# A change to a kernel

A Trainium2 kernel in raw Bass. Each change is traced through the code before it is run; then its result is given, and at the end why.

## The inputs

From the reference program:

~~~python
kernel_name = 'mk_xattn_ffn_d2_seqx_r8_b82d88'
~~~

The reference program's inputs, by name, type and shape:

~~~text
x: float32 [1, 1024, 128]
ctx_1024: float32 [1, 6404, 128]
L0_xattn_ln_m_g: float32 [128]
L0_xattn_ln_m_b: float32 [128]
L0_xattn_ln_l_g: float32 [128]
L0_xattn_ln_l_b: float32 [128]
L0_xattn_Wq: float32 [128, 1024]
L0_xattn_Wkv: float32 [128, 2048]
L0_xattn_Wout: float32 [1024, 128]
L0_ffn_controller: float32 [128, 32, 4]
L0_ffn_f1: float32 [128, 32, 4, 32]
L0_ffn_bias: float32 [32, 4, 32]
L0_ffn_f2: float32 [32, 4, 32, 128]
L1_xattn_w_cq: float32 [128]
L1_xattn_b_cq: float32 []
L1_xattn_w_c: float32 [128]
L1_xattn_b_c: float32 []
L1_xattn_w_q: float32 [128]
L1_xattn_b_q: float32 []
L1_xattn_W_l: float32 [128, 512]
L1_xattn_b_l: float32 [128]
L1_ffn_Wc: float32 [128, 32, 4]
L1_ffn_bc: float32 [32, 4]
L1_ffn_W1: float32 [32, 4, 128, 32]
L1_ffn_b1: float32 [32, 4, 32]
L1_ffn_W2: float32 [32, 4, 128, 32]
L1_ffn_b2: float32 [32, 4, 128]
~~~

## The kernel

This version passes the check below. Parts that the changes do not touch are left out, as marked.

~~~python
from contextlib import ExitStack
import concourse.bass as bass
from concourse import mybir
F32 = mybir.dt.float32
F16 = mybir.dt.float16
BF16 = mybir.dt.bfloat16
ALU = mybir.AluOpType
ACT = mybir.ActivationFunctionType
AX = mybir.AxisListType
P = 128
TOKENS, CONTEXT, D = 1024, 6404, 128
TOKEN_TILES = TOKENS // P
CTX_TILES = CONTEXT // P
CTX_ROWS = CTX_TILES * P
TAIL = CONTEXT - CTX_ROWS
EPS = 1e-5
HEADS, DH = 16, 64
KEYS = CONTEXT + TOKENS
# ... lines 19 to 22 left out
BANK = 512
K_CHUNKS = -(-KEYS // BANK)
# ... lines 25 to 31 left out
REST_COL = MAX_CHUNKS * 2 * BANK
# ... lines 33 to 41 left out
class Steps:
    def __init__(self, engine, sem):
        self.engine, self.sem, self.count = engine, sem, 0
# ... lines 45 to 47 left out
    def link(self, instruction):
        self.done(instruction)
        self.engine.wait_ge(self.sem, self.count)
# ... lines 51 to 55 left out
    def sb(self, name, shape, dtype=F32):
        return self.enter_context(self.nc.sbuf_tensor(f"{self.name}_{name}", shape, dtype))
# ... lines 58 to 79 left out
def norm_moments(dve, steps, ns, lo, hi, n=P):
    st = ns.stats
    a, b, var, mean = (t[0:n, lo:hi] for t in (ns.a, ns.b, ns.var, ns.mean))
    steps.done(dve.tensor_tensor(a, st[0:n, lo:hi, 1], st[0:n, lo:hi, 4], op=ALU.add))
    steps.done(dve.tensor_tensor(b, st[0:n, lo:hi, 1], st[0:n, lo:hi, 4], op=ALU.subtract))
    steps.link(dve.tensor_tensor(var, st[0:n, lo:hi, 2], st[0:n, lo:hi, 5], op=ALU.add))
    steps.done(dve.tensor_scalar(mean, a, 0.5, None, ALU.mult))
    steps.done(dve.tensor_scalar(var, var, 1.0 / D, EPS, ALU.mult, ALU.add))
    steps.link(dve.tensor_tensor(b, b, b, op=ALU.mult))
    dve.scalar_tensor_tensor(var, b, 0.25, var, ALU.mult, ALU.add).then_inc(ns.var_ready, 1)
def norm_rstd(dve, steps, ns, lo, hi, turn, n=P):
    var, std, r, a = (t[0:n, lo:hi] for t in (ns.var, ns.std, ns.rstd, ns.a))
    dve.wait_ge(ns.std_ready, turn)
    steps.link(dve.reciprocal(r, std))
    steps.link(dve.tensor_tensor(a, r, r, op=ALU.mult))
    steps.link(dve.tensor_tensor(a, a, var, op=ALU.mult))
    steps.link(dve.tensor_scalar(a, a, -0.5, 1.5, ALU.mult, ALU.add))
    steps.link(dve.tensor_tensor(r, r, a, op=ALU.mult))
def norm_sqrt(act, ns, lo, hi, turn, n=P):
    act.wait_ge(ns.var_ready, turn)
    act.activation(ns.std[0:n, lo:hi], ns.var[0:n, lo:hi], ACT.Sqrt).then_inc(ns.std_ready, 1)
def normalize(dve, out, in_, ns, t, n=P):
    return dve.tensor_scalar(out, in_, ns.mean[0:n, t:t + 1], ns.rstd[0:n, t:t + 1], ALU.subtract, ALU.mult)
# ... lines 103 to 108 left out
def stage_prepare(nc, pers, A):
    sc = Scope(nc, "prep", pers.whole)
    with sc:
        ctx = sc.sb("ctx", [P, CTX_TILES, D])
        tail = sc.sb("tail", [TAIL, D])
        lat = sc.sb("lat", [P, TOKEN_TILES, D])
# ... lines 115 to 118 left out
        full = sc.sb("full", [P, NF, BANK])
# ... lines 120 to 132 left out
        X, kvh, kvl, ident = pers.X, pers.kvh, pers.kvl, pers.ident
        def tiles_of(c):
            return [t for t in range(4 * c, min(4 * c + 4, KEY_TILES))]
        def width(c):
            return min(BANK, KEYS - c * BANK)
        block = sc.enter_context(nc.Block())
        @block.sync
        def _(sp):
            sp.dma_start(X[:, :, :], A["x"][0].rearrange("(t p) d -> p t d", p=P)).then_inc(x_in, 16)
# ... lines 142 to 145 left out
            sp.dma_start(tail[:, :], A["ctx"][0, CTX_ROWS:CONTEXT, :]).then_inc(tail_in, 16)
        @block.scalar
        def _(act):
# ... lines 149 to 158 left out
            for r in range(2):
                act.activation(pers.wk_h[:, :, r, :], wkv[:, 0:1024].rearrange("p (h d) -> p h d", d=DH), ACT.Copy)\
                   .then_inc(w_high, 1)
                act.activation(pers.wq_h[:, :, r, :], wq[:, :].rearrange("p (h d) -> p h d", d=DH), ACT.Copy)\
                   .then_inc(w_high, 1)
            act.activation(pers.wv_h[:, :], wkv[:, 1024:2048], ACT.Copy).then_inc(w_high, 1)
            act.wait_ge(g_in, 64)
            for c in range(K_CHUNKS):
# ... lines 167 to 169 left out
                w = width(c)
# ... lines 171 to 179 left out
                for o0, o1, kind in parts:
                    g, b = gains[:, kind:kind + 1], gains[:, kind + 1:kind + 2]
                    last = act.activation(full[:, c % NF, o0:o1], T[c % NF][:, o0:o1], ACT.Identity, bias=b, scale=g)
                    if o1 == w:
                        last.then_inc(full_ready, 1)
                    last = act.activation(kvh[:, c * BANK + o0:c * BANK + o1], T[c % NF][:, o0:o1], ACT.Identity,
                                          bias=b, scale=g)
# ... lines 187 to 195 left out
        def _(dve):
            steps = Steps(dve, vec)
            dve.wait_ge(x_in, 16)
            for t in range(TOKEN_TILES):
                last = dve.bn_stats(nx.stats[:, t, :], X[:, t, :])
            steps.link(last)
            norm_moments(dve, steps, nx, 0, TOKEN_TILES)
            norm_rstd(dve, steps, nx, 0, TOKEN_TILES, 1)
            for t in range(TOKEN_TILES):
                last = normalize(dve, lat[:, t, :], X[:, t, :], nx, t)
            steps.link(last)
            for t in range(TOKEN_TILES):
                last = dve.bn_stats(nl.stats[:, t, :], lat[:, t, :])
            steps.link(last)
            norm_moments(dve, steps, nl, 0, TOKEN_TILES)
            norm_rstd(dve, steps, nl, 0, TOKEN_TILES, 1)
            for n in range(CL):
# ... lines 213 to 215 left out
                steps.link(last)
                norm_moments(dve, steps, nk, n * PER, (n + 1) * PER)
            dve.wait_ge(tail_in, 16)
            steps.link(dve.bn_stats(nk.stats[0:TAIL, CTX_TILES, :], tail[:, :]))
# ... lines 220 to 222 left out
            def low_parts(c):
                dve.wait_ge(full_ready, c + 1)
                dve.wait_ge(high_ready, c + 1)
                k = slice(c * BANK, c * BANK + width(c))
                dve.tensor_tensor(kvl[:, k], full[:, c % NF, 0:width(c)], kvh[:, k], op=ALU.subtract)\
# ... lines 228 to 261 left out
def stage_attention(nc, pers, A):
    sc = Scope(nc, "att", pers.whole)
    with sc:
# ... lines 265 to 271 left out
        scores16 = [sc.sb(f"scores16_{n}", [P, 2 * BANK], BF16) for n in range(2)]
        running = [sc.sb(f"running{n}", [P, 2 * BANK], BF16) for n in range(2)]
# ... lines 274 to 276 left out
        rden = sc.sb("rden", [P, TOKEN_TILES])
        zeros = sc.sb("zeros", [P, BANK], F16)
        warm = sc.sb("warm", [1, 1])
        S = [pers.banks[:, 2 * n:2 * n + 2, :].rearrange("p b q -> p (b q)") for n in range(2)]
        X = pers.banks[:, 4:6, :]
# ... lines 282 to 293 left out
        def kwidth(c):
            return min(BANK, KEYS - c * BANK)
        def bank(c):
            return S[c % 4 // 2][:, (c % 2) * BANK:(c % 2) * BANK + kwidth(c)]
        def group(g):
            return list(range(8 * g, min(8 * g + 8, KEY_TILES)))
        def projection_order(first):
            order = []
            for c in range(REST_STEPS):
                order += [("k", c)] + ([] if first else [("rest", c)])
            order += [("k", 4), ("k", 5)] + ([] if first else [("top", 0)])
# ... lines 305 to 310 left out
        def _(pe):
            def project_k(a, c, first):
                if c >= 4:
                    pe.wait_ge(k_split, a * K_CHUNKS + c - 3)
                elif not first:
                    pe.wait_ge(k_split, a * K_CHUNKS)
                    pe.wait_ge(exp_done, EXP0 + (a - 1) * KEY_TILES)
                r = kvh[:, c * BANK:c * BANK + kwidth(c)]
                rl = kvl[:, c * BANK:c * BANK + kwidth(c)]
# ... lines 320 to 324 left out
            def project_v(a, g):
# ... lines 326 to 331 left out
                for t in group(g):
                    n = TAIL if t == FULL_TILES else P
                    o = X[0:n, g % 2, (t % 8) * DH:(t % 8 + 1) * DH]
# ... lines 335 to 339 left out
            def project_q(a, i, first):
                if not first:
                    pe.wait_ge(top_placed, a)
                r = kvh[:, LATENT_COL + i * BANK:LATENT_COL + (i + 1) * BANK]
                rl = kvl[:, LATENT_COL + i * BANK:LATENT_COL + (i + 1) * BANK]
                wh = pers.wq_h[:, dyn(a), :, :].rearrange("p a r d -> p (a r d)")
                wl = pers.wq_l[:, dyn(a), :, :].rearrange("p a r d -> p (a r d)")
                pe.matmul(X[:, i, :], wh, r, start=True, stop=False)
                pe.matmul(X[:, i, :], wh, rl, start=False, stop=False)
                pe.matmul(X[:, i, :], wl, r, start=False, stop=True).then_inc(q_projected, 1)
            def project(a, first=False):
                for what, n in projection_order(first):
                    if what == "k":
                        project_k(a, n, first)
# ... lines 354 to 357 left out
                    elif what == "q":
                        project_q(a, n, first)
                    else:
                        project_v(a, n)
            def max_slot(m, j, c, slot, ready):
# ... lines 363 to 368 left out
                par = m % 2
                lhs = qc[:, dyn(par), dyn(j * P, P)].rearrange("p a q -> p (a q)")
                for i in range(2):
                    rhs = kc[:, dyn(par), (2 * c + i) * BANK:(2 * c + i + 1) * BANK].rearrange("p a q -> p (a q)")
                    last = pe.matmul(X[:, i, :], lhs, rhs, start=True, stop=True)
                last.then_inc(max_scored, 1)
            def rest_step(m, r):
# ... lines 376 to 379 left out
                par = m % 2
                for i in range(2):
                    j = 2 * r + i
                    lhs = qc[:, dyn(par), j * P:(j + 1) * P].rearrange("p a q -> p (a q)")
                    rhs = kc[:, dyn(par), REST_COL:KEYS].rearrange("p a q -> p (a q)")
                    last = pe.matmul(X[:, i, 0:REST], lhs, rhs, start=True, stop=True)
                last.then_inc(rest_scored, 1)
            def spread_top(m):
                pe.wait_ge(top_ready, m + 1)
                for j in range(TOKEN_TILES):
                    o = X[DH:P, j // 4, (j % 4) * P:(j % 4 + 1) * P]
                    last = pe.matmul(o, top[:, j:j + 1].to_broadcast([P, DH]), ident[:, :], start=True, stop=True)
                last.then_inc(top_spread, 1)
            def score(b, t, tile, after_projection):
                if after_projection is None:
                    pe.wait_ge(exp_done, EXP0 + b * KEY_TILES + tile - 1)
                elif after_projection:
                    pe.wait_ge(k_split, (b + 2) * K_CHUNKS)
                else:
                    pe.wait_ge(exp_done, EXP0 + b * KEY_TILES)
                par = b % 2
                st = S[t % 2]
                for lhs, rhs, start in ((kc, qc, True), (kd, qd, False)):
                    w = lhs[:, dyn(par), dyn(tile * P, P)].rearrange("p a q -> p (a q)")
                    for i in range(2):
                        r = rhs[:, dyn(par), i * BANK:(i + 1) * BANK].rearrange("p a q -> p (a q)")
                        last = pe.matmul(st[:, i * BANK:(i + 1) * BANK], w, r, start=start, stop=not start)
                last.then_inc(scored, 1)
            def wait_on_zeros():
                pe.matmul(O[:, 0, 0:DH], zeros[:, 0:P], zeros[:, 0:DH], start=False, stop=False, skip_group_check=True)
            def apply_high(b, t, tile, n=P):
                par = b % 2
                high = v[0:n, dyn(par), dyn(tile), 0:DH + 1].rearrange("p a t c -> p (a t c)")
                low = v[0:n, dyn(par), dyn(tile), DH + 1:VCOLS].rearrange("p a t c -> p (a t c)")
# ... lines 414 to 432 left out
            def attend(b, with_max):
# ... lines 434 to 439 left out
                score(b, 0, 0, with_max)
                score(b, 1, 1, with_max)
                def tile_step(t, tile, slot, ready):
# ... lines 443 to 446 left out
                    score(b, t, tile + 2, None)
# ... lines 448 to 452 left out
                for t in range(LOOP_TILES, KEY_TILES):
# ... lines 454 to 456 left out
                    if t + 2 < KEY_TILES:
                        score(b, t, t + 2, None)
            pe.wait_ge(constants, 5)
            project(0, first=True)
# ... lines 461 to 473 left out
        def _(act):
            def project(a, first=False):
                par = a % 2
                for what, n in projection_order(first):
                    if what == "k":
                        act.wait_ge(k_projected, a * K_CHUNKS + n + 1)
                        o = kc[:, dyn(par), n * BANK:n * BANK + kwidth(n)].rearrange("p a q -> p (a q)")
                        act.activation(o, bank(n), ACT.Copy).then_inc(k_high, 1)
                    elif what == "q":
                        act.wait_ge(q_projected, a * 2 + n + 1)
                        o = qc[:, dyn(par), n * BANK:(n + 1) * BANK].rearrange("p a q -> p (a q)")
                        act.activation(o, X[:, n, :], ACT.Copy).then_inc(q_high, 1)
                    elif what == "v":
# ... lines 487 to 489 left out
                        o = v[:, dyn(par), whole[0]:whole[0] + w, 0:DH].rearrange("p a t c -> p (a t) c")
                        last = act.activation(o, X[:, n % 2, 0:w * DH].rearrange("p (t c) -> p t c", c=DH), ACT.Copy)
                        if w < len(group(n)):
                            o = v[0:TAIL, dyn(par), FULL_TILES, 0:DH].rearrange("p a c -> p (a c)")
                            last = act.activation(o, X[0:TAIL, n % 2, w * DH:(w + 1) * DH], ACT.Copy)
                        last.then_inc(v_high, 1)
            def copy_slot(m, j, half, c, slot):
# ... lines 497 to 503 left out
                act.activation(o[:, :], X[:, :, :].rearrange("p a q -> p (a q)"), ACT.Copy).then_inc(max_copied, 1)
            def exp(b, t, tile, n=P):
# ... lines 506 to 508 left out
                act.activation(prob[t % 2][0:n, :], S[t % 2][0:n, :], ACT.Exp, scale=SCALE).then_inc(exp_done, 1)
# ... lines 510 to 524 left out
            act.activation(warm[:, :], zeros[0:1, 0:1], ACT.Exp).then_inc(exp_done, 1)
            project(0, first=True)
# ... lines 527 to 536 left out
        def _(dve):
            def place_top(m):
                dve.wait_ge(top_spread, m + 1)
                o = qd[DH:P, dyn(m % 2), :].rearrange("p a q -> p (a q)")
                dve.tensor_scalar(o, X[DH:P, :, :].rearrange("p a q -> p (a q)"), -1.0, LIFT, ALU.mult, ALU.add)\
                   .then_inc(top_placed, 1)
            def split_k(a, c):
                par = a % 2
                dve.wait_ge(k_high, a * K_CHUNKS + c + 1)
                k = slice(c * BANK, c * BANK + kwidth(c))
                o = kd[0:DH, dyn(par), k].rearrange("p a q -> p (a q)")
                h = kc[0:DH, dyn(par), k].rearrange("p a q -> p (a q)")
                dve.tensor_tensor(o, bank(c)[0:DH, :], h, op=ALU.subtract).then_inc(k_split, 1)
            def split_v(a, g):
                par = a % 2
# ... lines 552 to 555 left out
                o = v[:, dyn(par), tt, DH + 1:VCOLS].rearrange("p a t c -> p (a t) c")
                h = v[:, dyn(par), tt, 0:DH].rearrange("p a t c -> p (a t) c")
                x = X[:, g % 2, 0:n * DH].rearrange("p (t c) -> p t c", c=DH)
                last = dve.tensor_tensor(o, x, h, op=ALU.subtract)
                if n < len(group(g)):
                    o = v[0:TAIL, dyn(par), FULL_TILES, DH + 1:VCOLS].rearrange("p a c -> p (a c)")
                    h = v[0:TAIL, dyn(par), FULL_TILES, 0:DH].rearrange("p a c -> p (a c)")
                    last = dve.tensor_tensor(o, X[0:TAIL, g % 2, n * DH:(n + 1) * DH], h, op=ALU.subtract)
                last.then_inc(v_split, 1)
            def split_q(a, i):
                par = a % 2
                dve.wait_ge(q_high, a * 2 + i + 1)
                k = slice(i * BANK, (i + 1) * BANK)
                top_half = qc[0:DH, dyn(par), k].rearrange("p a q -> p (a q)")
                low_half = qc[DH:P, dyn(par), k].rearrange("p a q -> p (a q)")
                dve.tensor_copy(qd[0:DH, dyn(par), k].rearrange("p a q -> p (a q)"), top_half).then_inc(q_split, 1)
                dve.tensor_tensor(low_half, X[DH:P, i, :], low_half, op=ALU.subtract).then_inc(q_split, 1)
            def project(a, first=False):
                for what, n in projection_order(first):
# ... lines 575 to 586 left out
            def take_slot(m, j, half, c, slot):
# ... lines 588 to 594 left out
                if c == MAX_CHUNKS - 1:
                    dve.wait_ge(max_taken, taken)
                    dve.tensor_tensor(r[:, 0:BANK], r[:, 0:BANK], r[:, BANK:2 * BANK], op=ALU.max)\
                       .then_inc(folded, 1)
                    dve.wait_ge(folded, m * TOKEN_TILES + j + 1)
                    dve.tensor_reduce(loop_max[:, dyn(j)], r[:, 0:BANK], axis=AX.X, op=ALU.max)\
                       .then_inc(max_reduced, 1)
            def rest_step(m, r):
                dve.wait_ge(rest_scored, m * REST_STEPS + r + 1)
                dve.tensor_reduce(rest_max[:, 2 * r:2 * r + 2], X[:, :, 0:REST], axis=AX.X, op=ALU.max)\
# ... lines 605 to 620 left out
            def attend(b, with_max):
# ... lines 622 to 637 left out
                r = rden[:, :].rearrange("p (b j) -> p b j", b=2)
                dve.reciprocal(r, sums[:, :, :, DH]).then_inc(inverted, 1)
                dve.wait_ge(inverted, b + 1)
                for i in range(2):
                    o = att[:, 4 * i:4 * i + 4, dyn(b * DH, DH)]
                    last = dve.tensor_tensor(o, sums[:, i, :, 0:DH], spread_columns(rden[:, 4 * i:4 * i + 4], DH),
                                             op=ALU.mult)
# ... lines 645 to 656 left out
            project(0, first=True)
# ... lines 658 to 670 left out
def stage_attention_out(nc, pers, A):
    sc = Scope(nc, "wout", pers.whole)
    KT = HEADS * DH // P
    with sc:
        wout = sc.sb("w", [P, KT, D])
        att_t = [sc.sb(f"att_t{n}", [P, KT, P]) for n in range(2)]
        T = [pers.banks[:, 2 * n:2 * n + 2, :].rearrange("p b (k q) -> p (b k) q", q=P) for n in range(2)]
        Y = [pers.banks[:, 4 + n, 0:D] for n in range(2)]
        w_in, transposed, front_copied, back_copied, multiplied, added = (
            sc.sem(n) for n in ("w_in", "transposed", "front_copied", "back_copied", "multiplied", "added"))
        X, att, ident = pers.X, pers.att, pers.ident
# ... lines 682 to 687 left out
            def transpose(j):
                if j >= 2:
                    pe.wait_ge(front_copied, j - 1)
                    pe.wait_ge(back_copied, j - 1)
                for k in range(KT):
                    last = pe.transpose(T[j % 2][:, k, :], att[:, j, k * P:(k + 1) * P], ident[:, :])
                last.then_inc(transposed, 1)
# ... lines 695 to 714 left out
        def _(act):
            for j in range(TOKEN_TILES):
                o, i = copy(act, j, 0)
                act.activation(o, i, ACT.Copy).then_inc(front_copied, 1)
        @block.vector
        def _(dve):
            for j in range(TOKEN_TILES + 1):
# ... lines 722 to 724 left out
                if j >= 1:
                    dve.wait_ge(multiplied, j)
                    dve.tensor_tensor(X[:, j - 1, :], Y[(j - 1) % 2][:, :], X[:, j - 1, :], op=ALU.add)\
                       .then_inc(added, 1)
def stage_experts(nc, pers, A, name, layer, out=None):
    sc = Scope(nc, name, pers.whole)
    second = layer == 1
    W = P // GROUP
    with sc:
        n = sc.sb("n", [P, TOKEN_TILES, D])
# ... lines 735 to 737 left out
        down = sc.sb("down", [P, EXPERTS, D])
# ... lines 739 to 749 left out
        result = sc.sb("result", [P, GROUPS, D])
        if second:
            control_bias = sc.sb("control_bias", [P, 1])
            down_bias = sc.sb("down_bias", [P, D])
# ... lines 754 to 756 left out
        B = [pers.banks[:, i, :] for i in range(NB)]
        names = ("control_in up_in down_in bias_in tie_ready vec normalized transposed copied scored picked "
                 "pick_transposed pick_copied took took_copied up_done hidden_zeroed biased_ready hidden_front hidden_back bias_transposed "
                 "bias_copied down_transposed down_copied down_done down_read result_transposed result_copied "
                 "returned added stored").split()
        s = {x: sc.sem(x) for x in names}
        X, ident = pers.X, pers.ident
        block = sc.enter_context(nc.Block())
        @block.sync
        def _(sp):
# ... lines 767 to 773 left out
            if out is not None:
                view = out[0].rearrange("(t p) d -> p t d", p=P)
                for i in range(2):
                    sp.wait_ge(s["added"], i + 1)
                    sp.dma_start(view[:, 4 * i:4 * i + 4, :], X[:, 4 * i:4 * i + 4, :]).then_inc(s["stored"], 16)
                sp.wait_ge(s["stored"], 32)
# ... lines 780 to 786 left out
        def _(act):
# ... lines 788 to 795 left out
            for i in range(2):
                act.wait_ge(s["transposed"], i + 1)
                act.activation(n_t[:, i * BANK:(i + 1) * BANK], B[i][:, :], ACT.Copy).then_inc(s["copied"], 1)
            act.wait_ge(s["bias_transposed"], 1)
            act.activation(up_bias_t[:, :], B[6][:, 0:EXPERTS], ACT.Copy).then_inc(s["bias_copied"], 1)
            if second:
                for k in range(EXPERTS // W):
                    act.wait_ge(s["down_transposed"], k + 1)
                    act.activation(down[:, 4 * k:4 * k + 4, :], B[6 + k % 2][:, :].rearrange("p (e d) -> p e d", d=D),
                                   ACT.Copy).then_inc(s["down_copied"], 1)
            for i in range(2):
                act.wait_ge(s["pick_transposed"], i + 1)
                act.activation(pick[:, 4 * i:4 * i + 4, :], B[i][:, :].rearrange("p (t c) -> p t c", c=ES), ACT.Copy)\
# ... lines 809 to 815 left out
            for k in range(EXPERTS // W):
                act.wait_ge(s["down_done"], k + 1)
                act.activation(result_t[:, k * 4 * SETS:(k + 1) * 4 * SETS, :],
                               B[k % 4][:, :].rearrange("p (c g) -> p c g", g=GROUPS), ACT.Copy)\
                   .then_inc(s["down_read"], 1)
        @block.vector
        def _(dve):
            steps = Steps(dve, s["vec"])
            for t in range(TOKEN_TILES):
                last = dve.bn_stats(ns.stats[:, t, :], X[:, t, :])
            steps.link(last)
            norm_moments(dve, steps, ns, 0, TOKEN_TILES)
            norm_rstd(dve, steps, ns, 0, TOKEN_TILES, 1)
            for t in range(TOKEN_TILES):
                normalize(dve, n[:, t, :], X[:, t, :], ns, t).then_inc(s["normalized"], 1)
# ... lines 831 to 835 left out
            for i in range(2):
                dve.wait_ge(s["scored"], i + 1)
                g = slice(i * H, (i + 1) * H)
                bias = control_bias[:, 0:1] if second else 0.0
                steps.link(dve.scalar_tensor_tensor(logits[:, g, :], B[2 + i][:, :].rearrange("p (g t) -> p g t", t=GROUP),
                                                    bias, tied, ALU.add, ALU.add))
                steps.link(dve.tensor_reduce(largest[:, g], logits[:, g, :], axis=AX.X, op=ALU.max))
# ... lines 843 to 851 left out
            for i in range(2):
                dve.wait_ge(s["up_done"], i + 1)
                e = slice(i * EXPERTS // 2, (i + 1) * EXPERTS // 2)
                dve.tensor_tensor(biased[:, e, :], B[i][:, :].rearrange("p (e g) -> p e g", g=GROUPS),
                                  spread_columns(up_bias_t[:, e], GROUPS), op=ALU.add).then_inc(s["biased_ready"], 1)
# ... lines 857 to 862 left out
            for k in range(GROUPS // 4):
                dve.wait_ge(s["result_transposed"], k + 1)
                o = result[:, 4 * k:4 * k + 4, :]
                i_ = B[4 + k % 2][:, :].rearrange("p (g d) -> p g d", d=D)
                if second:
                    if k == 0:
                        dve.wait_ge(s["bias_in"], 32)
                    b = down_bias[:, :].rearrange("p (one d) -> p one d", one=1).to_broadcast([P, 4, D])
                    dve.tensor_tensor(o, i_, b, op=ALU.add).then_inc(s["result_copied"], 1)
                else:
                    dve.tensor_copy(o, i_).then_inc(s["result_copied"], 1)
            for i in range(2):
                dve.wait_ge(s["returned"], i + 1)
                x = X[:, 4 * i:4 * i + 4, :]
                dve.tensor_tensor(x, B[6 + i][:, :].rearrange("p (t d) -> p t d", d=D), x, op=ALU.add)\
                   .then_inc(s["added"], 1)
        @block.tensor
        def _(pe):
# ... lines 881 to 886 left out
            for i in range(2):
                pe.wait_ge(s["copied"], i + 1)
                pe.matmul(B[2 + i][:, :], control[:, :], n_t[:, i * BANK:(i + 1) * BANK], start=True, stop=True)\
# ... lines 890 to 915 left out
                        last = pe.matmul(B[2 + g][:, t * ES:(t + 1) * ES], n[r, j, :], pick[r, j, :], start=True,
                                         stop=True)
                    last.then_inc(s["took"], 1)
            pe.wait_ge(s["up_in"], 16)
            pe.wait_ge(s["took_copied"], 2 * W)
            for c in range(ES):
                e, q = c // SETS, c % SETS
                o = B[e // 16][q * ESIZE:(q + 1) * ESIZE, (e % 16) * GROUPS:(e % 16 + 1) * GROUPS]
                last = pe.matmul(o, up[:, c, :], taken_t[:, :, c], start=True, stop=True)
                if c % (ES // 2) == ES // 2 - 1:
                    last.then_inc(s["up_done"], 1)
            pe.wait_ge(s["hidden_front"], 1)
            pe.wait_ge(s["hidden_back"], 1)
            if second:
                pe.wait_ge(s["down_copied"], EXPERTS // W)
            else:
                pe.wait_ge(s["down_in"], 16)
            for k in range(EXPERTS // W):
                if k >= 4:
                    pe.wait_ge(s["down_read"], k - 3)
                for e in range(4):
                    last = pe.matmul(B[k % 4][:, e * P:(e + 1) * P], down[:, 4 * k + e, :],
                                     hidden[:, 4 * k + e, :, :].rearrange("p s g -> p (s g)"), start=True, stop=True)
                last.then_inc(s["down_done"], 1)
            pe.wait_ge(s["down_read"], EXPERTS // W)
            for k in range(GROUPS // 4 + 1):
                if k < GROUPS // 4:
                    if k >= 2:
                        pe.wait_ge(s["result_copied"], k - 1)
                    for i in range(4):
                        last = pe.transpose(B[4 + k % 2][:, i * P:(i + 1) * P], result_t[:, :, 4 * k + i], ident[:, :])
                    last.then_inc(s["result_transposed"], 1)
                if k >= 1:
                    j = k - 1
                    pe.wait_ge(s["result_copied"], k)
                    for i in range(W):
                        g = 4 * j + i
                        last = pe.matmul(B[6 + j // 4][i * GROUP:(i + 1) * GROUP, (j % 4) * D:(j % 4 + 1) * D],
                                         pick_t[:, g, :], result[:, g, :], start=True, stop=True)
                    if j % 4 == 3:
                        last.then_inc(s["returned"], 1)
def stage_cross(nc, pers, A):
# ... lines 958 to 963 stand in the diff
        ctx_h = sc.sb("ctx_h", [P, QT, D], F16)
        ctx_l = sc.sb("ctx_l", [P, QT, D], F16)
        q_h = sc.sb("q_h", [P, CONTEXT], F16)
        q_l = sc.sb("q_l", [P, CONTEXT], F16)
        c = sc.sb("c", [P, TOKEN_TILES, D])
        c_t = sc.sb("c_t", [P, TOKENS])
        m_t = sc.sb("m_t", [P, TOKENS])
        m_h = sc.sb("m_h", [P, TOKENS], F16)
        m_l = sc.sb("m_l", [P, TOKENS], F16)
        w = sc.sb("w", [P, 3])
        bs = sc.sb("bs", [P, 4])
        scores = sc.sb("scores", [P, 2, CONTEXT])
        NPT = 3
        pt_h = sc.sb("pt_h", [P, NPT, BANK], F16)
        pt_l = sc.sb("pt_l", [P, NPT, BANK], F16)
# ... lines 979 to 984 stand in the diff
        c2q_t = sc.sb("c2q_t", [P, TOKENS])
        mixed_t = sc.sb("mixed_t", [P, TOKENS])
        back_t = sc.sb("back_t", [P, TOKENS])
        wl = sc.sb("wl", [P, 4, P])
        wl_t = sc.sb("wl_t", [P, 4, P])
        bl = sc.sb("bl", [P, D])
        level = sc.sb("level", [P, TOKEN_TILES])
        level_max = sc.sb("level_max", [P, 1])
        all_max = sc.sb("all_max", [P, 1])
        neg_all_max = sc.sb("neg_all_max", [P, 1])
        row_max = sc.sb("row_max", [1, P])
        one_max = sc.sb("one_max", [1, 1])
        b_att = sc.sb("b_att", [P, TOKEN_TILES])
        ones = sc.sb("ones", [P, P])
        q2c = sc.sb("q2c", [P, 1])
        rsum = sc.sb("rsum", [P, 1])
        ns = NormState(sc, "ns", TOKEN_TILES)
        B = [pers.banks[:, i, :] for i in range(8)]
        names = ("ctx_in tail_in w_in bl_in vec normalized transposed copied m_ready m_high m_split q_transposed "
                 "q_high q_split rows_high rows_split scored stored max_ready exponents probs_t probs_high probs_split "
                 "applied applied_read ready_ones wl_transposed wl_copied level_done level_ready row_ready "
                 "row_taken one_ready spread spread_read weights_ready summed summed_read c2q_ready c2q_transposed "
                 "c2q_copied factors projected added").split()
        s = {x: sc.sem(x) for x in names}
        X, ident = pers.X, pers.ident
        block = sc.enter_context(nc.Block())
        def width(k):
            return min(BANK, CONTEXT - k * BANK)
        def tiles_of(k):
            return list(range(4 * k, min(4 * k + 4, QT)))
        def rows(t):
            return TAIL if t == CTX_TILES else P
        def spans(k):
            whole = len([t for t in tiles_of(k) if t < CTX_TILES])
            out = [(0, whole * P, P)] if whole else []
# ... lines 1020 to 1025 stand in the diff
            sp.dma_start(tail[:, :], A["ctx"][0, CTX_ROWS:CONTEXT, :]).then_inc(s["tail_in"], 16)
        @block.gpsimd
        def _(pool):
            pool.memset(ones[:, :], 1.0).then_inc(s["ready_ones"], 1)
        @block.scalar
        def _(act):
            for i, v in enumerate((A["w_cq"], A["w_q"], A["w_c"])):
                act.dma_start(w[:, i:i + 1], column(v)).then_inc(s["w_in"], 16)
            for i, v in enumerate((A["b_c"], A["b_q"], A["b_cq"])):
                act.dma_start(bs[:, i:i + 1], v.partition_broadcast(P)).then_inc(s["w_in"], 16)
            act.dma_start(wl[:, :, :], A["w_l"].rearrange("o (k i) -> o k i", k=4)).then_inc(s["w_in"], 16)
            act.dma_start(bl[:, :], A["b_l"].partition_broadcast(P)).then_inc(s["bl_in"], 16)
            norm_sqrt(act, ns, 0, TOKEN_TILES, 1)
            for i in range(2):
                act.wait_ge(s["transposed"], i + 1)
                act.activation(c_t[:, i * BANK:(i + 1) * BANK], B[i][:, :], ACT.Copy).then_inc(s["copied"], 1)
            act.wait_ge(s["m_ready"], 1)
            act.activation(m_h[:, :], m_t[:, :], ACT.Copy).then_inc(s["m_high"], 1)
            act.wait_ge(s["ctx_in"], 16)
            act.wait_ge(s["tail_in"], 16)
            act.activation(ctx_h[0:TAIL, CTX_TILES, :], tail[:, :], ACT.Copy).then_inc(s["rows_high"], 1)
            for k in range(QC):
                act.wait_ge(s["q_transposed"], k + 1)
                act.activation(q_h[:, k * BANK:k * BANK + width(k)], B[2 + k % 4][:, 0:width(k)], ACT.Copy)\
                   .then_inc(s["q_high"], 1)
                t = slice(4 * k, min(4 * k + 4, CTX_TILES))
# ... lines 1052 to 1074 stand in the diff
                act.wait_ge(s["c2q_transposed"], i + 1)
                act.activation(c2q_t[:, i * BANK:(i + 1) * BANK], B[i][:, :], ACT.Copy).then_inc(s["c2q_copied"], 1)
        @block.vector
        def _(dve):
            steps = Steps(dve, s["vec"])
            for t in range(TOKEN_TILES):
                last = dve.bn_stats(ns.stats[:, t, :], X[:, t, :])
            steps.link(last)
            norm_moments(dve, steps, ns, 0, TOKEN_TILES)
            norm_rstd(dve, steps, ns, 0, TOKEN_TILES, 1)
            for t in range(TOKEN_TILES):
                normalize(dve, c[:, t, :], X[:, t, :], ns, t).then_inc(s["normalized"], 1)
            dve.wait_ge(s["w_in"], 16 * 7)
            steps.done(dve.tensor_tensor(bs[:, 3:4], bs[:, 0:1], bs[:, 1:2], op=ALU.add))
            dve.wait_ge(steps.sem, steps.count)
            steps.link(dve.tensor_tensor(bs[:, 3:4], bs[:, 3:4], bs[:, 2:3], op=ALU.add))
            dve.wait_ge(s["copied"], 2)
            dve.tensor_scalar(m_t[:, :], c_t[:, :], w[:, 0:1], w[:, 1:2], ALU.mult, ALU.add).then_inc(s["m_ready"], 1)
            dve.wait_ge(s["m_high"], 1)
            dve.tensor_tensor(m_l[:, :], m_t[:, :], m_h[:, :], op=ALU.subtract).then_inc(s["m_split"], 1)
            dve.wait_ge(s["rows_high"], 1)
            dve.tensor_tensor(ctx_l[0:TAIL, CTX_TILES, :], tail[:, :], ctx_h[0:TAIL, CTX_TILES, :], op=ALU.subtract)\
               .then_inc(s["rows_split"], 1)
            for k in range(QC):
                dve.wait_ge(s["q_high"], k + 1)
                r = slice(k * BANK, k * BANK + width(k))
                dve.tensor_tensor(q_l[:, r], B[2 + k % 4][:, 0:width(k)], q_h[:, r], op=ALU.subtract)\
                   .then_inc(s["q_split"], 1)
                dve.wait_ge(s["rows_high"], k + 2)
                t = slice(4 * k, min(4 * k + 4, CTX_TILES))
                dve.tensor_tensor(ctx_l[:, t, :], ctx[:, t, :], ctx_h[:, t, :], op=ALU.subtract)\
# ... lines 1106 to 1117 stand in the diff
                steps.link(dve.tensor_reduce(top[:, i:i + 1], chunk_max[:, :], axis=AX.X, op=ALU.max))
                dve.tensor_scalar(neg_top[:, i:i + 1], top[:, i:i + 1], -1.0, None, ALU.mult).then_inc(s["max_ready"], 1)
            def split_chunk(i, k):
# ... lines 1121 to 1145 stand in the diff
            dve.tensor_reduce(one_max[:, :], B[4][0:1, 0:P], axis=AX.X, op=ALU.max).then_inc(s["one_ready"], 1)
            dve.wait_ge(s["spread"], 1)
            dve.tensor_scalar(neg_all_max[:, :], B[5][:, 0:1], -1.0, None, ALU.mult).then_inc(s["spread_read"], 1)
            dve.wait_ge(s["summed"], 1)
            steps.link(dve.reciprocal(rsum[:, :], B[4][:, 0:1]))
            steps.link(dve.tensor_scalar(q2c[:, :], B[5][:, 0:1], rsum[:, 0:1], None, ALU.mult))
            steps.done(dve.tensor_scalar(back_t[:, :], c_t[:, :], q2c[:, 0:1], None, ALU.mult))
            dve.wait_ge(s["c2q_copied"], 2)
            dve.tensor_tensor(mixed_t[:, :], c_t[:, :], c2q_t[:, :], op=ALU.mult).then_inc(s["factors"], 1)
            dve.wait_ge(s["bl_in"], 16)
            for i in range(2):
                for t in range(4 * i, 4 * i + 4):
                    last = dve.tensor_tensor(X[:, t, :], X[:, t, :], bl[:, :], op=ALU.add)
            steps.link(last)
            for i in range(2):
                dve.wait_ge(s["projected"], i + 1)
                x = X[:, 4 * i:4 * i + 4, :]
                dve.tensor_tensor(x, B[2 + i][:, :].rearrange("p (t d) -> p t d", d=D), x, op=ALU.add)\
                   .then_inc(s["added"], 1)
        @block.tensor
        def _(pe):
            for t in range(TOKEN_TILES):
                pe.wait_ge(s["normalized"], t + 1)
                last = pe.transpose(B[t // 4][:, (t % 4) * P:(t % 4 + 1) * P], c[:, t, :], ident[:, :])
                if t % 4 == 3:
                    last.then_inc(s["transposed"], 1)
            pe.wait_ge(s["w_in"], 16 * 7)
            for k in range(4):
                last = pe.transpose(B[6][:, k * P:(k + 1) * P], wl[:, k, :], ident[:, :])
            last.then_inc(s["wl_transposed"], 1)
            pe.wait_ge(s["copied"], 2)
            for t in range(TOKEN_TILES):
                last = pe.matmul(B[7][:, t:t + 1], c_t[:, t * P:(t + 1) * P], w[:, 2:3], start=True, stop=True)
            last.then_inc(s["level_done"], 1)
            pe.wait_ge(s["ctx_in"], 16)
            pe.wait_ge(s["tail_in"], 16)
            for k in range(QC):
                if k >= 4:
                    pe.wait_ge(s["q_split"], k - 3)
                for t in tiles_of(k):
                    n = rows(t)
                    src = ctx[:, t, :] if t < CTX_TILES else tail[:, :]
                    last = pe.transpose(B[2 + k % 4][:, (t % 4) * P:(t % 4) * P + n], src, ident[0:n, 0:n])
                last.then_inc(s["q_transposed"], 1)
            pe.wait_ge(s["m_split"], 1)
            pe.wait_ge(s["q_split"], QC)
            pe.wait_ge(s["rows_split"], QC + 1)
# ... lines 1193 to 1241 stand in the diff
            pe.wait_ge(s["one_ready"], 1)
            pe.matmul(B[5][:, 0:1], ones[0:1, :], one_max[:, :], start=True, stop=True).then_inc(s["spread"], 1)
            pe.wait_ge(s["applied_read"], TOKEN_TILES)
            for t in range(TOKEN_TILES):
                last = pe.transpose(B[t // 4][:, (t % 4) * P:(t % 4 + 1) * P], c2q[:, t, :], ident[:, :])
                if t % 4 == 3:
                    last.then_inc(s["c2q_transposed"], 1)
            pe.wait_ge(s["weights_ready"], 1)
            for t in range(TOKEN_TILES):
                pe.matmul(B[4][:, 0:1], ones[:, :], b_att[:, t:t + 1], start=t == 0, stop=t == TOKEN_TILES - 1)
            for t in range(TOKEN_TILES):
                last = pe.matmul(B[5][:, 0:1], c[:, t, :], b_att[:, t:t + 1], start=t == 0, stop=t == TOKEN_TILES - 1)
            last.then_inc(s["summed"], 1)
            pe.wait_ge(s["factors"], 1)
            for t in range(TOKEN_TILES):
                for n, part in enumerate((c_t, c2q_t, mixed_t, back_t)):
                    last = pe.matmul(B[2 + t // 4][:, (t % 4) * D:(t % 4 + 1) * D], part[:, t * P:(t + 1) * P],
                                     wl_t[:, n, :], start=n == 0, stop=n == 3)
                if t % 4 == 3:
                    last.then_inc(s["projected"], 1)
class Persistent:
    def __init__(self, sc):
        self.whole = sc
        self.X = sc.sb("X", [P, TOKEN_TILES, D])
        self.ident = sc.sb("ident", [P, P])
        self.banks = sc.ps("banks", [P, 8, BANK])
def for_attention(pers, sc):
    pers.kvh = sc.sb("kvh", [P, KEYS], F16)
    pers.kvl = sc.sb("kvl", [P, KEYS], F16)
    pers.wk_h = sc.sb("wk_h", [P, HEADS, 2, DH], F16)
    pers.wk_l = sc.sb("wk_l", [P, HEADS, 2, DH], F16)
    pers.wq_h = sc.sb("wq_h", [P, HEADS, 2, DH], F16)
    pers.wq_l = sc.sb("wq_l", [P, HEADS, 2, DH], F16)
    pers.wv_h = sc.sb("wv_h", [P, HEADS * DH], F16)
    pers.wv_l = sc.sb("wv_l", [P, HEADS * DH], F16)
    pers.att = sc.sb("att", [P, TOKEN_TILES, HEADS * DH])
def build(nc, a, out):
    attention = dict(x=a["x"], ctx=a["ctx_1024"], ln_m_g=a["L0_xattn_ln_m_g"], ln_m_b=a["L0_xattn_ln_m_b"],
                     ln_l_g=a["L0_xattn_ln_l_g"], ln_l_b=a["L0_xattn_ln_l_b"], wq=a["L0_xattn_Wq"],
                     wkv=a["L0_xattn_Wkv"], wout=a["L0_xattn_Wout"])
    experts0 = dict(control=a["L0_ffn_controller"], up=a["L0_ffn_f1"], up_bias=a["L0_ffn_bias"], down=a["L0_ffn_f2"])
    cross = dict(ctx=a["ctx_1024"], w_cq=a["L1_xattn_w_cq"], b_cq=a["L1_xattn_b_cq"], w_c=a["L1_xattn_w_c"],
# ... lines 1284 to 1304 left out
def kernel(**inputs):
# ... lines 1306 to 1317 left out
    out = nc.dram_tensor("out", (1, TOKENS, D), F32, kind="ExternalOutput").ap()
# ... lines 1319 to 1321 left out
~~~

## The check

Each version is built for the chip and then run in the instruction-level simulator with its race detector on. The run must end, and the outputs must be finite and agree with the reference within bounds. A version can fail by a data race, a semaphore race, a deadlock, NaN or inf, wrong values, a read of memory that it has not written, or a refusal by the build. The simulator fills memory that was never written with NaN and refuses most reads of bytes that still belong to an earlier tile.

## Change 1, to the kernel above

~~~diff
--- before.py
+++ after.py
@@ -958,6 +958,10 @@
     sc = Scope(nc, "cross", pers.whole)
     QT = CTX_TILES + 1
     QC = -(-CONTEXT // BANK)
+    PIECES = -(-QC // 2)
+    AHEAD = 3
+    SCORED_BY = QC - 1 - AHEAD
+    APPLY_LAG = 2
     with sc:
         ctx = sc.sb("ctx", [P, CTX_TILES, D])
         tail = sc.sb("tail", [TAIL, D])
@@ -979,6 +983,7 @@
         chunk_max = sc.sb("chunk_max", [P, QC])
         top = sc.sb("top", [P, TOKEN_TILES])
         neg_top = sc.sb("neg_top", [P, TOKEN_TILES])
+        den_parts = sc.sb("den_parts", [P, TOKEN_TILES, PIECES])
         den = sc.sb("den", [P, TOKEN_TILES])
         rden = sc.sb("rden", [P, TOKEN_TILES])
         c2q = sc.sb("c2q", [P, TOKEN_TILES, D])
@@ -1020,6 +1025,10 @@
             if CTX_TILES in tiles_of(k):
                 out.append((whole * P, (whole + 1) * P, TAIL))
             return out
+        def scored_in(k):
+            if k < AHEAD:
+                return [2 * k, 2 * k + 1]
+            return [k + AHEAD] if k <= SCORED_BY else []
         @block.sync
         def _(sp):
             sp.dma_start(ctx[:, :, :], A["ctx"][0, 0:CTX_ROWS, :].rearrange("(p t) d -> p t d", p=P)).then_inc(s["ctx_in"], 16)
@@ -1052,23 +1061,25 @@
                 act.activation(ctx_h[:, t, :], ctx[:, t, :], ACT.Copy).then_inc(s["rows_high"], 1)
             act.wait_ge(s["wl_transposed"], 1)
             act.activation(wl_t[:, :, :].rearrange("p k o -> p (k o)"), B[6][:, :], ACT.Copy).then_inc(s["wl_copied"], 1)
-            def exponents(i, par):
+            def exponents(i, p):
                 act.wait_ge(s["max_ready"], i + 1)
-                act.activation(scores[:, par, :], scores[:, par, :], ACT.Exp, bias=neg_top[:, i:i + 1],
-                               accum_out=den[:, i:i + 1]).then_inc(s["exponents"], 1)
+                x = scores[:, i % 2, 2 * p * BANK:min(2 * (p + 1) * BANK, CONTEXT)]
+                act.activation(x, x, ACT.Exp, bias=neg_top[:, i:i + 1], accum_out=den_parts[:, i, p:p + 1])\
+                   .then_inc(s["exponents"], 1)
+            exponents(0, 0)
             for i in range(TOKEN_TILES):
-                if i == 0:
-                    exponents(0, 0)
                 for k in range(QC):
+                    if k % 2 == 0 and k // 2 + 1 < PIECES:
+                        exponents(i, k // 2 + 1)
+                    if k == QC - 1 and i + 1 < TOKEN_TILES:
+                        exponents(i + 1, 0)
                     act.wait_ge(s["probs_t"], i * QC + k + 1)
                     if i * QC + k >= NPT:
                         act.wait_ge(s["applied"], i * QC + k - NPT + 1)
                     x = (i * QC + k) % NPT
                     for lo, hi, n in spans(k):
-                        last = act.activation(pt_h[0:n, x, lo:hi], B[4 + (i * QC + k) % 3][0:n, lo:hi], ACT.Copy)
+                        last = act.activation(pt_h[0:n, x, lo:hi], B[3 + (i * QC + k) % 3][0:n, lo:hi], ACT.Copy)
                     last.then_inc(s["probs_high"], 1)
-                if i + 1 < TOKEN_TILES:
-                    exponents(i + 1, (i + 1) % 2)
             act.wait_ge(s["spread_read"], 1)
             act.activation(b_att[:, :], level[:, :], ACT.Exp, bias=neg_all_max[:, 0:1]).then_inc(s["weights_ready"], 1)
             for i in range(2):
@@ -1106,12 +1117,12 @@
                    .then_inc(s["rows_split"], 1)
             dve.wait_ge(s["level_done"], 1)
             steps.link(dve.tensor_scalar(level[:, :], B[7][:, 0:TOKEN_TILES], bs[:, 3:4], None, ALU.add))
-            def store_chunk(i, k, first):
+            def store_chunk(i, k):
                 x = i * QC + k
                 dve.wait_ge(s["scored"], x + 1)
                 if k == 0 and i >= 2:
                     dve.wait_ge(s["probs_t"], (i - 1) * QC)
-                dve.tensor_scalar(scores[:, i % 2, k * BANK:k * BANK + width(k)], B[x % 4][:, 0:width(k)], 0.0, None,
+                dve.tensor_scalar(scores[:, i % 2, k * BANK:k * BANK + width(k)], B[x % 3][:, 0:width(k)], 0.0, None,
                                   ALU.add, ALU.max, accum_out=chunk_max[:, k:k + 1]).then_inc(s["stored"], 1)
             def tile_max(i):
                 dve.wait_ge(s["stored"], (i + 1) * QC)
@@ -1121,25 +1132,29 @@
                 x = i * QC + k
                 dve.wait_ge(s["probs_high"], x + 1)
                 for lo, hi, n in spans(k):
-                    last = dve.tensor_tensor(pt_l[0:n, x % NPT, lo:hi], B[4 + x % 3][0:n, lo:hi],
+                    last = dve.tensor_tensor(pt_l[0:n, x % NPT, lo:hi], B[3 + x % 3][0:n, lo:hi],
                                              pt_h[0:n, x % NPT, lo:hi], op=ALU.subtract)
                 last.then_inc(s["probs_split"], 1)
             def finish_tile(i):
                 dve.wait_ge(s["applied"], (i + 1) * QC)
+                steps.link(dve.tensor_reduce(den[:, i:i + 1], den_parts[:, i, :], axis=AX.X, op=ALU.add))
                 steps.link(dve.reciprocal(rden[:, i:i + 1], den[:, i:i + 1]))
-                dve.tensor_scalar(c2q[:, i, :], B[7][:, 0:D], rden[:, i:i + 1], None, ALU.mult)\
+                dve.tensor_scalar(c2q[:, i, :], B[6 + i % 2][:, 0:D], rden[:, i:i + 1], None, ALU.mult)\
                    .then_inc(s["applied_read"], 1)
             for k in range(QC):
-                store_chunk(0, k, True)
+                store_chunk(0, k)
             tile_max(0)
             for i in range(TOKEN_TILES):
                 for k in range(QC):
                     if i + 1 < TOKEN_TILES:
-                        store_chunk(i + 1, k, False)
+                        for n in scored_in(k):
+                            store_chunk(i + 1, n)
+                        if k == SCORED_BY:
+                            tile_max(i + 1)
                     split_chunk(i, k)
-                if i + 1 < TOKEN_TILES:
-                    tile_max(i + 1)
-                finish_tile(i)
+                    if k == APPLY_LAG and i:
+                        finish_tile(i - 1)
+            finish_tile(TOKEN_TILES - 1)
             steps.link(dve.tensor_tensor(level[:, :], level[:, :], top[:, :], op=ALU.add))
             dve.tensor_reduce(level_max[:, :], level[:, :], axis=AX.X, op=ALU.max).then_inc(s["level_ready"], 1)
             dve.wait_ge(s["row_ready"], 1)
@@ -1193,49 +1208,50 @@
             pe.wait_ge(s["wl_copied"], 1)
             def score(i, k):
                 x = i * QC + k
-                if x >= 4:
-                    pe.wait_ge(s["stored"], x - 3)
+                if x >= 3:
+                    pe.wait_ge(s["stored"], x - 2)
                 ch, cl = (m[:, i * P:(i + 1) * P] for m in (m_h, m_l))
                 r = slice(k * BANK, k * BANK + width(k))
-                o = B[x % 4][:, 0:width(k)]
+                o = B[x % 3][:, 0:width(k)]
                 pe.matmul(o, ch, q_h[:, r], start=True, stop=False)
                 pe.matmul(o, ch, q_l[:, r], start=False, stop=False)
                 pe.matmul(o, cl, q_h[:, r], start=False, stop=True).then_inc(s["scored"], 1)
             def transpose(i, k):
                 x = i * QC + k
-                if k == 0:
-                    pe.wait_ge(s["exponents"], i + 1)
+                if k % 2 == 0:
+                    pe.wait_ge(s["exponents"], i * PIECES + k // 2 + 1)
                 if x >= 3:
                     pe.wait_ge(s["probs_split"], x - 2)
                 for t in tiles_of(k):
                     n = rows(t)
-                    last = pe.transpose(B[4 + x % 3][0:n, (t % 4) * P:(t % 4 + 1) * P],
+                    last = pe.transpose(B[3 + x % 3][0:n, (t % 4) * P:(t % 4 + 1) * P],
                                         scores[:, i % 2, t * P:t * P + n], ident[:, :])
                 last.then_inc(s["probs_t"], 1)
             def apply(i, k):
                 x = i * QC + k
-                if k == 0 and i >= 1:
-                    pe.wait_ge(s["applied_read"], i)
+                if k == 0 and i >= 2:
+                    pe.wait_ge(s["applied_read"], i - 1)
                 pe.wait_ge(s["probs_split"], x + 1)
                 for t in tiles_of(k):
                     n = rows(t)
                     col = slice((t % 4) * P, (t % 4 + 1) * P)
                     ph, pl = pt_h[0:n, x % NPT, col], pt_l[0:n, x % NPT, col]
-                    o = B[7][:, 0:D]
+                    o = B[6 + i % 2][:, 0:D]
                     pe.matmul(o, ph, ctx_h[0:n, t, :], start=t == 0, stop=False)
                     pe.matmul(o, ph, ctx_l[0:n, t, :], start=False, stop=False)
                     last = pe.matmul(o, pl, ctx_h[0:n, t, :], start=False, stop=t == CTX_TILES)
                 last.then_inc(s["applied"], 1)
             for k in range(QC):
                 score(0, k)
-            for i in range(TOKEN_TILES):
-                for k in range(QC + 1):
-                    if k < QC:
-                        if i + 1 < TOKEN_TILES:
-                            score(i + 1, k)
-                        transpose(i, k)
-                    if k >= 1:
-                        apply(i, k - 1)
+            for x in range(TOKEN_TILES * QC + APPLY_LAG):
+                i, k = divmod(x, QC)
+                if i + 1 < TOKEN_TILES:
+                    for n in scored_in(k):
+                        score(i + 1, n)
+                if i < TOKEN_TILES:
+                    transpose(i, k)
+                if x >= APPLY_LAG:
+                    apply(*divmod(x - APPLY_LAG, QC))
             pe.wait_ge(s["level_ready"], 1)
             pe.wait_ge(s["ready_ones"], 1)
             pe.transpose(B[4][0:1, 0:P], level_max[:, :], ident[:, :]).then_inc(s["row_ready"], 1)
~~~

### Trace

1. The hunks, in order.
- Constants: QC = ceil(6404/512) = 13, PIECES = 7, AHEAD = 3, SCORED_BY = 9, APPLY_LAG = 2. CTX_TILES = 50, TAIL = 4, QT = 51.
- New SBUF tensor `den_parts` [128, 8, 7] fp32, 224 bytes a partition.
- `scored_in(k)`: which chunks of tile i+1 are scored at step k.
- ScalarE: `exponents` is cut into 7 pieces of 1024 columns with `accum_out=den_parts`; the `pt_h` copy reads B[3 + x % 3].
- VectorE `store_chunk`: reads B[x % 3].
- VectorE `split_chunk` reads B[3 + x % 3]; `finish_tile` reduces `den_parts`, reads B[6 + i % 2]; `tile_max` and `finish_tile` move.
- TensorE: scores go to B[0..2], transposes to B[3..5], apply to B[6], B[7]; waits on `stored`, `exponents`, `applied_read` change; one flat loop with lag 2.

2. Coverage. `scored_in` gives [0,1], [2,3], [4,5] for k = 0..2, then 6..12 for k = 3..9. All 13 chunks come in ascending order on both engines, so `scored` and `stored` still count x + 1. Pieces: p = 0 is columns 0:1024, p = 6 is 6144:6404, which is chunk 12 (width 260). Piece 0 is issued before the loop or at k = 12 of the tile before; pieces 1..6 at k = 0, 2, ..., 10; at k = 12, 7 < 7 is false. `exponents` counts 7i + p + 1, and `transpose(i, k)` waits for `i * PIECES + k // 2 + 1`, the piece holding chunks k and k+1. The last wait is 49 + 6 + 1 = 56, the total. Odd k follows the wait of k−1 on the same queue.

3. Score banks B[0..2]. `score` x overwrites the bank of x−3 and waits `stored >= x - 2`, the count after store x−3. First uses: B[0], B[1] were read by the `c_t` copies, closed by `pe.wait_ge(s["copied"], 2)`; B[2] by the `q_h` copy and `q_l` split, closed by `pe.wait_ge(s["q_split"], QC)`, each split having waited on `q_high`.

4. Transpose banks B[3..5]. The same `q_split` wait frees them from the q phase. `transpose` x waits `probs_split >= x - 2`; split x−3 waited `probs_high >= x - 2`, so both readers are finished. ScalarE and VectorE never read one bank together, since `split_chunk` waits on `probs_high`.

5. Apply banks. Tile 0 now writes B[6], last read by the `wl_t` copy: `pe.wait_ge(s["wl_copied"], 1)` precedes. Tile 1 writes B[7], last read by the `level` instruction. `apply(1, 0)` has no `applied_read` wait, but waits `probs_split >= 14`; that split is issued on VectorE after `steps.link` of the `level` instruction, which waits for its completion. For i >= 2, `applied_read >= i - 1` means `finish_tile(i-2)` has read B[6 + i % 2]. `finish_tile(i-1)` reads one bank while tile i accumulates in the other. Each group starts at t == 0 with `start`, alone in its bank.

6. `scores` halves. Does `store_chunk(i+1, 0)` overwrite half (i+1) % 2 before the transposes of tile i−1 finish? With index i+1 the wait is `probs_t >= i * QC`, all transposes of tile i−1, each of which waited on its exponent piece. Later chunks follow on the same queue. The read side: `exponents(i+1, p)` waits `max_ready >= i + 2`, and `tile_max(i+1)` first waits `stored >= (i + 2) * QC`. Both directions hold.

7. `chunk_max`. `tile_max(i+1)` at k = 9 reads it inside `steps.link`, so the read completes before `store_chunk(i+2, 0)` writes it. The first case is `tile_max(0)` before `store_chunk(1, 0)`, closed by the same link.

8. `den_parts`. Written by ScalarE as accumulator output, 7 columns per tile, each once; all 56 are written by step 2. Is the reduce in `finish_tile(i)` ordered after piece 6? It waits `applied >= (i + 1) * QC`; `apply(i, 12)` waited `probs_split`, which waited `probs_high`, which waited `probs_t`, and `transpose(i, 12)` waited for `exponents >= 7i + 7`. The chain is all semaphores on producing instructions. `den` is then linked before the reciprocal. Each activation must give its own piece's sum; whether the accumulator restarts per instruction the Trainium skill does not say, but the earlier kernel used each instruction's `accum_out` as one tile's denominator and gave right values, so the sum starts fresh. The bias `neg_top[:, i]` is equal across pieces, so the sum of parts is the denominator.

9. `pt_h`, `pt_l` slots, NPT = 3. The copy for x waits `applied >= x - 2`, apply x−3 finished with the slot; split x follows through `probs_high`. Does lag 2 block? `apply(x-3)` is issued on TensorE at step x−1, after `transpose(x-1)`, and needs split x−3 and, at the first chunk of a tile i >= 2, `applied_read >= i - 1`. Nothing in that waits for copy x.

10. Deadlock, first steps. TensorE scores 0..12 against VectorE stores 0..12, then `tile_max(0)`. Step x = 0: `score(1,0)` (13) waits `stored >= 11`, `score(1,1)` (14) waits 12, both met. VectorE stores 13, 14, then `split_chunk(0,0)`; ScalarE runs pieces 0, 1, then copy 0 after `transpose(0,0)`. Step 1: score 15 waits `stored >= 13`, score 16 waits 14 (store 13, done in VectorE's k = 0). Generally the scores of step k need stores from VectorE step k−1 or earlier, which come after split k−2, whose transpose TensorE has issued.

11. Tile boundary, i = 0 to 1. ScalarE at k = 12 runs `exponents(1, 0)`, needing `max_ready >= 2`, raised at VectorE k = 9, before split 9; no dependence on copy 12. TensorE step 13: `score(2,0)` (26) waits `stored >= 24`, met; `transpose(1,0)` waits `exponents >= 8`, `probs_split >= 11`; then `apply(0,11)`. VectorE `store_chunk(2,0)` waits `probs_t >= 13`, met at step 12. `finish_tile(0)` at (1,2), after split 15, waits `applied >= 13`, issued at step 14 and needing split 12. `apply(2,0)` at step 28 waits `applied_read >= 1`, long met. No cycle.

12. Last steps. x runs to 105; at 104, 105, i = 8, so only `apply(7,11)`, `apply(7,12)` run; `applied` reaches 104 = 8 × 13 for `finish_tile(7)`; `applied_read` reaches 8. Then the transpose into B[4] waits `level_ready`, raised on VectorE after `finish_tile(7)`, whose `steps.link` waits follow every split; B[4] and B[5] readers are done. The `c2q` transposes into B[0], B[1] wait `applied_read >= 8`, after all stores. Later writes to B[2], B[3] wait on `factors`.

13. Semaphores. Each changed one (`exponents`, `scored`, `stored`, `applied`, `applied_read`, `max_ready`) has a single incrementing engine in fixed order. Space grows by 224 bytes; the SBUF total cannot be formed from the printed lines. Operands are of kinds legal for their engines: a free-axis reduce on VectorE from SBUF, one PSUM input per instruction.

14. Weighing. No fault was followed to a failure. The riskiest new access is the reduce of `den_parts`, closed by `dve.wait_ge(s["applied"], (i + 1) * QC)` through the chain in step 8; next is `apply(1,0)` into B[7], closed by `pe.wait_ge(s["probs_split"], x + 1)`. Arithmetic changes only in summation order. The version is expected to pass.

Verdict before the run: it passes the check (chance of passing: 90 in 100).

### Result

The version passed the check.

## Why change 1 passed

A near version failed with a data race:

~~~text
PsumBankConflict: PSUM bank conflict (core 0): DVE READ(all_banks) and the earlier PE WRITE(all_banks) both use PSUM bank 7, partitions 0-31, and nothing orders them: the earlier instruction is PE instruction #33077 and engine DVE is only synchronized with PE instructions through #33037.
Prior Instruction I-9766 :  PE Matmult out=[dt.float32@all_banks_set+3712:[[4096, 128], [1, 128]]] in=[dt.float16@cross_ctx_l_set+1024:[[6528, 128], [1, 128]], dt.float16@cross_pt_h_set:[[1536, 128], [1, 128]]] start_tensor_calc=False stop_tensor_calc=False tile_size=(128, 128) tile_position=(0, 0) 
[cut]
~~~

From that version to this one (the hunks that bear on the fault; 4 others are left out):

~~~diff
--- before.py
+++ after.py
@@ -1140,5 +1140,5 @@
                 steps.link(dve.tensor_reduce(den[:, i:i + 1], den_parts[:, i, :], axis=AX.X, op=ALU.add))
                 steps.link(dve.reciprocal(rden[:, i:i + 1], den[:, i:i + 1]))
-                dve.tensor_scalar(c2q[:, i, :], B[7][:, (i % 2) * D:(i % 2 + 1) * D], rden[:, i:i + 1], None, ALU.mult)\
+                dve.tensor_scalar(c2q[:, i, :], B[6 + i % 2][:, 0:D], rden[:, i:i + 1], None, ALU.mult)\
                    .then_inc(s["applied_read"], 1)
             for k in range(QC):
@@ -1209,9 +1209,9 @@
             def score(i, k):
                 x = i * QC + k
-                if x >= 4:
-                    pe.wait_ge(s["stored"], x - 3)
+                if x >= 3:
+                    pe.wait_ge(s["stored"], x - 2)
                 ch, cl = (m[:, i * P:(i + 1) * P] for m in (m_h, m_l))
                 r = slice(k * BANK, k * BANK + width(k))
-                o = B[x % 4][:, 0:width(k)]
+                o = B[x % 3][:, 0:width(k)]
                 pe.matmul(o, ch, q_h[:, r], start=True, stop=False)
                 pe.matmul(o, ch, q_l[:, r], start=False, stop=False)
@@ -1237,5 +1237,5 @@
                     col = slice((t % 4) * P, (t % 4 + 1) * P)
                     ph, pl = pt_h[0:n, x % NPT, col], pt_l[0:n, x % NPT, col]
-                    o = B[7][:, (i % 2) * D:(i % 2 + 1) * D]
+                    o = B[6 + i % 2][:, 0:D]
                     pe.matmul(o, ph, ctx_h[0:n, t, :], start=t == 0, stop=False)
                     pe.matmul(o, ph, ctx_l[0:n, t, :], start=False, stop=False)
~~~

With `APPLY_LAG = 2`, `finish_tile(i - 1)` runs on VectorE at k = 2 of tile i, and `apply` waits only for `applied_read >= i - 1`, so VectorE reads one tile's result while TensorE accumulates the next. What keeps this right is `o = B[6 + i % 2][:, 0:D]` with the matching read in `finish_tile`: neighbouring tiles use different banks, and a bank is rewritten only after its reader has finished.

The near version put both tiles in `B[7][:, (i % 2) * D:(i % 2 + 1) * D]`: disjoint columns, one bank. The message names a DVE read and a PE write on bank 7; I-9766 has inputs `cross_ctx_l_set` and `cross_pt_h_set`, the second matmul of `apply`, at +3712 = 7 × 512 + 128, the half of an odd tile. The reader is cut off from the message. The printed VectorE reads of `B[7]` in this stage are the `level` instruction, which completes before any split and so before any `apply`, and the `c2q` multiply in `finish_tile`, which leaves the latter. The rule is in the message and in the Trainium skill page "PSUM — Partial Sum Buffer": two engines in one bank and quadrant collide even at different addresses, so harm on a chip is expected (not run). The earlier kernel also used `B[7]`, protected by `pe.wait_ge(s["applied_read"], i)`. Freeing bank 6 is why the score ring shrinks to three banks with `stored >= x - 2`.

The trace in hindsight. The forecast was right. Step 5 decided it: "`finish_tile(i-1)` reads one bank while tile i accumulates in the other", with reuse closed by `applied_read >= i - 1`. Step 14 did not rank this bank separation as the riskiest access, although the near version broke exactly there. Step 8 leaned on the earlier kernel for the accumulator restarting per activation; the pass settles that in the simulator only. Step 13 left the SBUF total unformed because of left-out lines; the build accepted the 224 extra bytes.

To carry over. When a pipelining change loosens the wait between a PSUM accumulation and the VectorE read of the previous result, check that the two live results lie in different banks; disjoint columns of one bank still conflict.
